# A change to a kernel

A Trainium2 kernel in raw Bass. Each change is traced through the code before it is run; then its result is given, and at the end why.

## The inputs

The reference program's inputs, by name, type and shape:

~~~text
x: float32 [4, 256, 256]
ctx_2048: float32 [4, 64, 256]
mask_BxS2_ik0: int32 [4, 64]
mask_Bx1xSxS2_ff0: float32 [4, 1, 256, 64]
mask_BxS2_bf1: bool [4, 64]
L0_xattn_q_w: float32 [256, 256]
L0_xattn_q_b: float32 [256]
L0_xattn_kv_w: float32 [256, 512]
L0_xattn_kv_b: float32 [512]
L0_xattn_out_w: float32 [256, 256]
L0_xattn_out_b: float32 [256]
L0_xattn_postnorm_w: float32 [256]
L0_xattn_mlp_w1: float32 [256, 1024]
L0_xattn_mlp_b1: float32 [1024]
L0_xattn_mlp_w2: float32 [1024, 256]
L0_xattn_mlp_b2: float32 [256]
L1_xattn_Wq: float32 [256, 256]
L1_xattn_bq: float32 [256]
L1_xattn_Wk: float32 [256, 64]
L1_xattn_bk: float32 [64]
L1_xattn_Wv: float32 [256, 64]
L1_xattn_bv: float32 [64]
L1_xattn_Wo: float32 [256, 256]
L1_xattn_bo: float32 [256]
L1_xattn_gamma: float32 [256]
L1_xattn_beta: float32 [256]
L2_xattn_ln1_scale: float32 [256]
L2_xattn_ln1_offset: float32 [256]
L2_xattn_wq1: float32 [256, 2048]
L2_xattn_bq1: float32 [2048]
L2_xattn_wk1: float32 [256, 2048]
L2_xattn_bk1: float32 [2048]
L2_xattn_wv1: float32 [256, 2048]
L2_xattn_bv1: float32 [2048]
L2_xattn_wo1: float32 [2048, 256]
L2_xattn_bo1: float32 [256]
L2_xattn_bias_k1: float32 [1, 1, 16, 128]
L2_xattn_bias_v1: float32 [1, 1, 16, 128]
L2_xattn_ln2_scale: float32 [256]
L2_xattn_ln2_offset: float32 [256]
L2_xattn_wq2: float32 [256, 2048]
L2_xattn_bq2: float32 [2048]
L2_xattn_wk2: float32 [256, 2048]
L2_xattn_bk2: float32 [2048]
L2_xattn_wv2: float32 [256, 2048]
L2_xattn_bv2: float32 [2048]
L2_xattn_wo2: float32 [2048, 256]
L2_xattn_bo2: float32 [256]
L2_xattn_bias_k2: float32 [1, 1, 16, 128]
L2_xattn_bias_v2: float32 [1, 1, 16, 128]
L2_xattn_ln_mlp_scale: float32 [256]
L2_xattn_ln_mlp_offset: float32 [256]
L2_xattn_w_fc1: float32 [256, 1024]
L2_xattn_b_fc1: float32 [1024]
L2_xattn_w_fc2: float32 [1024, 256]
L2_xattn_b_fc2: float32 [256]
L3_xattn_ln1_w: float32 [256]
L3_xattn_ln1_b: float32 [256]
L3_xattn_q_w: float32 [256, 256]
L3_xattn_q_b: float32 [256]
L3_xattn_k_w: float32 [256, 256]
L3_xattn_k_b: float32 [256]
L3_xattn_v_w: float32 [256, 256]
L3_xattn_v_b: float32 [256]
L3_xattn_cproj_w: float32 [256, 256]
L3_xattn_cproj_b: float32 [256]
L3_xattn_ln2_w: float32 [256]
L3_xattn_ln2_b: float32 [256]
L3_xattn_fc_w: float32 [256, 1024]
L3_xattn_fc_b: float32 [1024]
L3_xattn_proj_w: float32 [1024, 256]
L3_xattn_proj_b: float32 [256]
~~~

## The kernel

This version passes the check below. Parts that the changes do not touch are left out, as marked.

~~~python
from contextlib import ExitStack
import concourse.bass as bass
from concourse import mybir
P = 128
B, S, D, T = 4, 256, 256, 64
NQ = B * S // P
NC = D // P
F = 4 * D
NF = F // P
H2, DH2 = 16, 128
# ... lines 11 to 16 stand in the diff
ALU = mybir.AluOpType
ACT = mybir.ActivationFunctionType
AX = mybir.AxisListType.X
# ... lines 20 to 22 left out
COLUMNS = [
# ... lines 24 to 37 left out
        self.filled, self.drained = filled, drained
# ... lines 39 to 42 left out
    def take(self, key, drains=1, among=(0, 1, 2)):
        s = next(x for x in self.order if x in among)
        before = self.owed[s]
# ... lines 46 to 51 left out
    def slot(self, key):
        return self.tiles[key][0]
    def full(self, key):
        s, n, _ = self.tiles[key]
        return self.filled[s], n
    def empty(self, key):
        s, _, n = self.tiles[key]
        return self.drained[s], n
def build(nc, t, out):
    ctx = ExitStack()
    with ctx:
        def sb(name, shape, dt=F32):
            return ctx.enter_context(nc.sbuf_tensor(name, shape, dt))
        def sem(name):
            return ctx.enter_context(nc.semaphore(name))
        wide_ps = ctx.enter_context(nc.psum_tensor("wide_ps", [P, 3, 1024], F32))
        narrow_ps = ctx.enter_context(nc.psum_tensor("narrow_ps", [P, 2, 512], F32))
        wide = Ring([sem(f"wide{i}_filled") for i in range(3)], [sem(f"wide{i}_drained") for i in range(3)])
        narrow = Ring([sem(f"narrow{i}_filled") for i in range(2)], [sem(f"narrow{i}_drained") for i in range(2)])
        ident = sb("ident", [P, P])
# ... lines 72 to 89 stand in the diff
        mv = sb("mv", [P, NQ, 2])
        veps = sb("veps", [P, NQ])
        rstd = sb("rstd", [P, NQ])
        scoresb = sb("scoresb", [P, 3, 16 * 65])
# ... lines 94 to 98 left out
        probsbT = sb("probsbT", [16, 2, P])
        mx = sb("mx", [P, 3, 16])
        sums = sb("sums", [P, 3, 16])
# ... lines 102 to 107 stand in the diff
        headbuf = sb("headbuf", [P, 1568])
        heads = headbuf[:].rearrange("p (a n) -> p a n", a=2)
        kT2 = headbuf[:, 0:NC * KEYS0].rearrange("p (c n) -> p c n", c=NC)
# ... lines 111 to 113 left out
        w0 = wstream
# ... lines 115 to 122 left out
        v_w1 = wsmall[:, 640:768].rearrange("p (c n) -> p c n", c=NC)
        out_w1 = wsmall[:, 768:1280].rearrange("p (c n) -> p c n", c=NC)
        vpad1 = region[:, 0:8192].rearrange("p (b r n) -> p b r n", b=B, r=16)
        kbd1 = region[:, 8192:16384].rearrange("p (c b h k) -> p c b h k", c=NC, b=B, h=16)
        G = region[:, 0:NC * H2 * NK2].rearrange("p (c h k) -> p c h k", c=NC, h=H2)
        VW = region[:, 8224:8224 + 8192].rearrange("p (b r n) -> p b r n", b=B, r=8)
        cB = xq[:, 0:H2 * NK2].rearrange("p (h k) -> p h k", h=H2)
# ... lines 130 to 133 left out
        proj_w3 = wstream[:, 6144:8192].rearrange("p (c n) -> p c n", c=NF)
        w3 = [wsmall[:, i * 512:(i + 1) * 512].rearrange("p (c n) -> p c n", c=NC) for i in range(4)]
# ... lines 136 to 142 stand in the diff
        link_pool = sem("pool_step")
        cols_zeroed = sem("cols_zeroed")
        stat_ready = sem("stat_ready")
        rstd_ready = sem("rstd_ready")
        xn_ready = sem("xn_ready")
        x2_ready = sem("x2_ready")
        row_added = sem("row_added")
        vzero = sem("vpad_zeroed")
        kbd_ready = sem("kbd_ready")
        vpad_ready = sem("vpad_ready")
        wk_ready = sem("wk_replicated")
        ctxd_ready = sem("ctx_doubled")
        max_ready = sem("max_ready")
        shifted = sem("scores_shifted")
        exp_done = sem("exp_done")
        rcp_ready = sem("rcp_ready")
        prob_ready = sem("probs_normalized")
        bias_key = sem("bias_key_copied")
        hot_ready = sem("bias_values_spread")
        ring_used = sem("ring_chunk_used")
        stored = sem("out_stored")
# ... lines 164 to 170 stand in the diff
        def column(name, i=0):
            r = colrow[name][0] + i
            return col[:, r // P, r % P:r % P + 1]
        def row(name):
            i = ROWS.index(name)
            return rows[:, i, :]
        units0 = [(b, q, r) for b in range(B) for q in range(2) for r in range(8)]
        units1 = [(q, c) for q in range(NQ) for c in range(NC)]
        units2 = [(q,) for q in range(NQ)]
        units3 = [(q,) for q in range(NQ)]
        base = {}
# ... lines 182 to 194 stand in the diff
            return bass.AP(tensor=a.tensor, offset=a.offset, ap=[list(a.ap[0])] + [list(d) for d in dims])
        def colrange(name):
# ... lines 197 to 200 left out
        def _(pe):
            mm = nc.tensor.matmul
            def take_wide(key, drains=1, among=(0, 1, 2)):
                s, before = wide.take(key, drains, among)
                if before:
                    pe.wait_ge(wide.drained[s], before)
                return wide_ps[:, s, :], wide.filled[s]
            def take_narrow(key, drains=1):
                s, before = narrow.take(key, drains)
                if before:
                    pe.wait_ge(narrow.drained[s], before)
                return narrow_ps[:, s, :], narrow.filled[s]
# ... lines 213 to 223 left out
            def norm_turn(k):
                turn(("ln", k), xn, lambda q: pe.wait_ge(xn_ready, k * NQ + q + 1), 2)
# ... lines 226 to 252 left out
            def project(layer, q, w, aokeys):
                ps, filled = take_narrow(("proj", layer, q))
                for key in aokeys:
                    pe.wait_ge(*narrow.empty(key))
# ... lines 257 to 259 left out
            def turn_probs(u):
                ps, filled = take_wide(("T", u), among=TURNS)
                pe.wait_ge(prob_ready, probcount[u + 1])
                n = 5 if u < len(units0) else 8
# ... lines 264 to 275 stand in the diff
            ps, filled = take_wide("ctxT")
            for c in range(NC):
                for j in range(2):
# ... lines 279 to 284 stand in the diff
            pe.wait_ge(ctxd_ready, 1)
            def keys0(b):
                ps, filled = take_wide(("k0", b), 2)
# ... lines 288 to 336 left out
            for step in range(-3, n0 + 2):
# ... lines 338 to 343 left out
                if 0 <= step - 1 < n0:
                    values0(step - 1)
# ... lines 346 to 371 stand in the diff
                if i == 0:
                    pe.wait_ge(*wide.empty(("q", 1, 0)))
                    pe.wait_ge(*wide.empty(("q", 1, 1)))
                    pe.wait_ge(kbd_ready, 2 * B + 2)
# ... lines 376 to 406 left out
            def head_products2(a, h):
# ... lines 408 to 420 left out
                for kc in range(NC):
                    m = nc.tensor.transpose(ps[:, 512 + kc * P:512 + (kc + 1) * P], wq[:, kc, o:o + P], ident[:])
                m.then_inc(filled, 1)
# ... lines 424 to 429 stand in the diff
                    hb = heads[:, h % 2, :]
                    ps, filled = take_wide(("G", a, h))
                    pe.wait_ge(*wide.empty(("kvq", a, h)))
                    pe.wait_ge(bias_key, a * H2 + h + 1)
# ... lines 434 to 465 left out
            def attend2(a):
                u0 = base["2a" if a == 0 else "2b"]
                for h in range(H2):
                    pe.wait_ge(*wide.empty(("G", a, h)))
                for step in range(-3, NQ + 1):
                    if 0 <= step < NQ:
                        turn_probs(u0 + step)
# ... lines 473 to 480 stand in the diff
                            m = nc.tensor.transpose(ps[0:16, P:2 * P], probsb[:, (u0 + step) % 2, :], ident[:])
                        m.then_inc(filled, 1)
                    if step >= 1:
                        q = step - 1
                        u = u0 + q
                        ps, filled = take_narrow(("proj", 2 + a, q))
                        pe.wait_ge(*wide.empty(("T", u)))
                        pe.wait_ge(*narrow.empty(("X", a, q)))
                        if q == 0:
                            for r in range(8):
                                pe.wait_ge(*wide.empty(("VW", a, r)))
                        for r in range(8):
                            mm(ps[:, 0:D], probsT[:, u % 2, r * P:(r + 1) * P], VW[:, q // 2, r, :],
                               start=r == 0, stop=False)
                        mm(ps[:, 0:D], probsbT[:, u % 2, :], vwb[:, :], start=False, stop=True).then_inc(filled, 1)
            precompute2(0)
# ... lines 497 to 509 stand in the diff
                ps, filled = take_wide(("S", base["3"] + q), among=SCORES)
                if q == 0:
                    pe.wait_ge(*wide.empty(("q", 3, 0)))
                    pe.wait_ge(*wide.empty(("q", 3, 1)))
                    pe.wait_ge(kbd_ready, 2 * B + 4)
# ... lines 515 to 542 left out
        def _(sp):
# ... lines 544 to 582 left out
            sp.dma_start(*halves(fc1_w2, t["L2_xattn_w_fc1"])).then_inc(load["mlp2"], 16)
            sp.dma_start(*halves(fc2_w2, t["L2_xattn_w_fc2"])).then_inc(load["mlp2"], 16)
            sp.wait_ge(*wide.full(("VW", 1, 7)))
            sp.dma_start(*halves(fc_w3, t["L3_xattn_fc_w"])).then_inc(load["mlp3"], 16)
            sp.dma_start(*halves(proj_w3, t["L3_xattn_proj_w"])).then_inc(load["mlp3"], 16)
            for q in range(NQ):
                sp.wait_ge(*narrow.empty(("down", 2, q)))
                sp.dma_start(out.rearrange("b (h p) d -> p (b h) d", p=P)[:, q, :], xB[:, q, :]).then_inc(stored, 16)
            sp.wait_ge(stored, 16 * NQ)
        @block.scalar
# ... lines 593 to 599 stand in the diff
                if name in ("L0_k_b", "L0_v_b"):
                    src = t["L0_xattn_kv_b"].rearrange("(r p two) -> two r p", r=2, two=2)[int(name == "L0_v_b")]
                    load_rows(name, src, apart=True)
                elif name in ("L1_bk", "L1_bv"):
                    r, _ = colrow[name]
                    for c in range(NC):
                        src = t[key].rearrange("(k d) -> k d", d=8)[4 * c:4 * c + 4].unsqueeze(1).broadcast_to([4, 4, 8]).unsqueeze(0)
                        act.dma_start(colraw[r % P + c:r % P + c + 1, r // P, :].rearrange("p (a b c) -> p a b c", a=4, b=4),
                                      src).then_inc(load["cols"], 16)
# ... lines 609 to 612 left out
            def evac(dst, src, ring, key, **kw):
                nc.scalar.activation(dst, src, ACT.Identity, **kw).then_inc(ring.drained[ring.slot(key)], 1)
# ... lines 615 to 619 left out
            def norm_turned(k, w, b):
                for half in range(2):
                    key = (("ln", k), half)
                    act.wait_ge(*wide.full(key))
                    for c in range(NC):
                        kw = {"scale": column(w, c)}
                        if b:
                            kw["bias"] = column(b, c)
                        evac(actT[:, c, half * 512:(half + 1) * 512],
                             wide_ps[:, wide.slot(key), c * 512:(c + 1) * 512], wide, key, **kw)
# ... lines 630 to 657 left out
            def exp0(u):
                key = ("S", u)
                act.wait_ge(max_ready, u + 1)
                if u >= 3:
                    act.wait_ge(prob_ready, probcount[u - 2])
                for i in range(2):
                    nc.scalar.activation(scoresb[:, u % 3, i * KEYS0:(i + 1) * KEYS0],
                                         wide_ps[:, wide.slot(key), i * 512:i * 512 + KEYS0], ACT.Exp,
                                         scale=1.0 / 16, bias=mx[:, u % 3, i:i + 1],
                                         accum_out=sums[:, u % 3, i:i + 1]).then_inc(wide.drained[wide.slot(key)], 1)
            def exp(u, n):
                act.wait_ge(shifted, shiftcount[u + 1])
                nc.scalar.activation(scoresb[:, u % 3, 0:n], scoresb[:, u % 3, 0:n], ACT.Exp).then_inc(exp_done, 1)
            def attended(layer, q, c, vb):
# ... lines 672 to 683 stand in the diff
            for step in range(-2, n0 + 2):
                if step - 2 >= 0 and units0[step - 2][2] % 4 == 3:
                    b, q, r = units0[step - 2]
                    attended(0, 2 * b + q, r // 4, "L0_v_b")
                if 0 <= step < n0:
                    probs_turned(step)
                if step + 2 < n0:
# ... lines 691 to 706 stand in the diff
                    attended(1, *units1[step - 2], "L1_bv")
                if 0 <= step < n1:
                    probs_turned(base["1"] + step)
                if step + 2 < n1:
                    exp(base["1"] + step + 2, 1024)
            def head2(a, h):
                key = ("kvq", a, h)
                act.wait_ge(*wide.full(key))
                ps = wide_ps[:, wide.slot(key), :]
                hb = heads[:, h % 2, :]
                evac(hb[:, 0:256], ps[:, 0:256], wide, key, bias=column(f"L2_bk{a + 1}", h))
                evac(hb[:, 257:513], ps[:, 256:512], wide, key, bias=column(f"L2_bv{a + 1}", h))
                nc.scalar.copy(hb[:, 256:257], column(f"L2_bias_k{a + 1}", h)).then_inc(bias_key, 1)
# ... lines 720 to 730 stand in the diff
                    if h % 2 == 1:
                        key = ("VW", a, h // 2)
                        act.wait_ge(*wide.full(key))
                        evac(VW[:, :, h // 2, :], wide_ps[:, wide.slot(key), :].rearrange("p (b n) -> p b n", b=B), wide, key)
            def attend2(a):
                u0 = base["2a" if a == 0 else "2b"]
                for step in range(-2, NQ):
                    if step >= 0:
                        probs_turned(u0 + step)
                    if step + 2 < NQ:
                        exp(u0 + step + 2, 16 * 65)
            precompute2(0)
# ... lines 743 to 753 stand in the diff
                if step >= 2:
                    key = ("ao", 3, step - 2)
                    act.wait_ge(*narrow.full(key))
                    for c in range(NC):
                        evac(qT[:, c, qoff(step - 2)], narrow_ps[:, narrow.slot(key), c * P:(c + 1) * P], narrow, key,
                             bias=column("L3_v_b", c))
# ... lines 760 to 766 left out
        def _(dve):
            v = nc.vector
            chain = [0]
            def link(ins):
# ... lines 771 to 799 stand in the diff
                key = ("S", u)
                dve.wait_ge(*wide.full(key))
                dve.wait_ge(prob_ready, probcount[u - 2])
                s3 = scoresb[:, u % 3, 0:16 * n_scores].rearrange("p (h k) -> p h k", h=16)
                v.scalar_tensor_tensor(out=s3[:, :, 0:T], in0=wide_ps[:, wide.slot(key), :].rearrange("p (h k) -> p h k", h=16),
                                       scalar=scale, in1=addend, op0=ALU.mult, op1=ALU.add
# ... lines 806 to 812 stand in the diff
                s3 = scoresb[:, u % 3, 0:16 * n_scores].rearrange("p (h k) -> p h k", h=16)
                link(v.tensor_reduce(sums[:, u % 3, :], s3, AX, ALU.add))
                v.reciprocal(rcp[:, u % 3, :], sums[:, u % 3, :]).then_inc(rcp_ready, 1)
            v.memset(colraw[:].rearrange("p a b -> p (a b)"), 0.0).then_inc(cols_zeroed, 1)
            link(v.memset(bvhot[:].rearrange("p a b -> p (a b)"), 0.0))
            dve.wait_ge(load["masks"], 48)
# ... lines 819 to 835 left out
            def front0(u):
                b, q, r = units0[u]
                key = ("S", u)
                dve.wait_ge(*wide.full(key))
# ... lines 840 to 844 left out
                link(v.tensor_reduce(mx[:, u % 3, 4:6], ps[:, :, 0:KEYS0], AX, ALU.max))
                v.tensor_scalar(mx[:, u % 3, 0:2], mx[:, u % 3, 4:6], -1.0 / 16, None, ALU.mult).then_inc(max_ready, 1)
# ... lines 847 to 867 stand in the diff
            for b in range(B):
                for c in range(NC):
                    for i in range(2):
                        dst = diagonal(region, b * 2048 + c * 1024 + 8 * i, [(288, 4), (144, 2), (1, 8)])
                        src = ps[:, b * 64 + c * 32:b * 64 + (c + 1) * 32].rearrange("p (k d) -> p k d", d=8).unsqueeze(2).broadcast_to([P, 4, 2, 8])
# ... lines 873 to 889 stand in the diff
                ps = wide_ps[:, wide.slot(key), :]
                v.tensor_copy(heads[:, h % 2, 513:769], ps[:, 512:768]).then_inc(wide.drained[wide.slot(key)], 1)
                v.tensor_tensor(vwb[:, :], ps[0:16, 768:1024], vwb[:, :], ALU.add
                                ).then_inc(wide.drained[wide.slot(key)], 1)
            def precompute2(a):
# ... lines 895 to 898 left out
                for h in range(H2):
# ... lines 900 to 902 left out
                    key = ("G", a, h)
# ... lines 904 to 944 stand in the diff
            for b in range(B):
                for i in range(2):
                    dst = diagonal(region, 12288 + b * 1024 + 16 * i, [(512, NC), (P + 32, 4), (1, 16)])
# ... lines 948 to 965 stand in the diff
            chain = [0]
            def link(ins):
                chain[0] += 1
                ins.then_inc(link_pool, 1)
                pool.wait_ge(link_pool, chain[0])
            def head_mask(tile, width, heads_):
                link(g.memset(tile[:], 1.0))
                link(g.affine_select(out=tile[:], in_=tile[:], compare_op=ALU.is_ge, fill=0.0, base=0,
# ... lines 974 to 986 stand in the diff
                g.tensor_tensor(s3, s3, mx[:, u % 3, :].unsqueeze(2).broadcast_to([P, 16, n_scores]), ALU.subtract
                                ).then_inc(shifted, 1)
            def normalize(u, n_scores):
                pool.wait_ge(rcp_ready, u + 1)
                pool.wait_ge(*wide.full(("T", u - 2)))
                s3 = scoresb[:, u % 3, 0:16 * n_scores].rearrange("p (h k) -> p h k", h=16)
                g.tensor_tensor(probs[:, u % 2, :].rearrange("p (h k) -> p h k", h=16), s3[:, :, 0:T],
                                rcp[:, u % 3, :].unsqueeze(2).broadcast_to([P, 16, T]), ALU.mult).then_inc(prob_ready, 1)
                if n_scores > T:
                    g.tensor_tensor(probsb[:, u % 2, :], s3[:, :, T], rcp[:, u % 3, :], ALU.mult).then_inc(prob_ready, 1)
            def normalize0(u):
                pool.wait_ge(rcp_ready, u + 1)
                if u >= 2:
                    pool.wait_ge(*wide.full(("T", u - 2)))
                s3 = scoresb[:, u % 3, 0:2 * KEYS0].rearrange("p (i k) -> p i k", i=2)
                for lo, hi, o in ((0, S, 0), (S, KEYS0, 2 * S)):
                    n = hi - lo
                    g.tensor_tensor(probs[:, u % 2, o:o + 2 * n].rearrange("p (i k) -> p i k", i=2), s3[:, :, lo:hi],
                                    rcp[:, u % 3, 0:2].unsqueeze(2).broadcast_to([P, 2, n]), ALU.mult).then_inc(prob_ready, 1)
            def spread_keys0(b):
                pool.wait_ge(*wide.empty(("k0", b)))
                for c in range(NC):
                    g.tensor_tensor(kbd0[b % 2][:, c], kT2[:, c, :].unsqueeze(1).broadcast_to([P, 8, KEYS0]),
                                    head16[:].unsqueeze(2).broadcast_to([P, 8, KEYS0]), ALU.mult).then_inc(kbd_ready, 1)
            def spread_keys(layer, kbd, mask, heads_):
                pool.wait_ge(*wide.empty(("k", layer)))
                for c in range(NC):
                    g.tensor_tensor(kbd[:, c],
                                    kT2[:, c, 0:256].rearrange("p (b k) -> p b k", b=B).unsqueeze(2).broadcast_to([P, B, heads_, T]),
                                    mask[:].unsqueeze(1).unsqueeze(3).broadcast_to([P, B, heads_, T]), ALU.mult
                                    ).then_inc(kbd_ready, 1)
# ... lines 1018 to 1023 left out
            pool.wait_ge(*wide.empty("ctxT"))
# ... lines 1025 to 1027 left out
            for i in range(2):
                g.memset(vpad0[i], 0.0).then_inc(vzero, 1)
# ... lines 1030 to 1087 stand in the diff
    from concourse.bass_utils import run_bass_kernel_spmd
    nc = bacc.Bacc("TRN2", target_bir_lowering=False, num_devices=1)
# ... lines 1090 to 1100 left out
~~~

## The check

Each version is built for the chip and then run in the instruction-level simulator with its race detector on. The run must end, and the outputs must be finite and agree with the reference within bounds. A version can fail by a data race, a semaphore race, a deadlock, NaN or inf, wrong values, a read of memory that it has not written, or a refusal by the build. The simulator fills memory that was never written with NaN and refuses most reads of bytes that still belong to an earlier tile.

## Change 1, to the kernel above

~~~diff
--- before.py
+++ after.py
@@ -11,6 +11,7 @@
 NK2 = B * T + 1
 KEYS0 = S + T
 GROUP = 4
+TURN_AT = 4
 NEG0 = -1.0e30
 NEG3 = -3.4028234663852886e38
 SCORES, TURNS = (0, 1), (2,)
@@ -72,18 +73,17 @@
         head16 = sb("head16", [P, 8])
         head8 = sb("head8", [P, 16])
         mhalf = sb("mhalf", [P, 1])
-        colraw = sb("colraw", [P, 2, P])
-        col = sb("col", [P, 2, P])
+        col = sb("col", [P, 3, P])
         rows = sb("rows", [P, len(ROWS), D])
         mask0 = sb("mask0", [P, B, T])
         mask1 = sb("mask1", [P, NQ, T])
         mask3 = sb("mask3", [P, B, T])
         xq = sb("xq", [P, 4112])
-        xA = xq[:, 0:2048].rearrange("p (q d) -> p q d", q=NQ)
+        xA = xq[:, 2064:4112].rearrange("p (q d) -> p q d", q=NQ)
         xB = sb("xB", [P, NQ, D])
         xn = sb("xn", [P, NQ, D])
         actT = sb("actT", [P, NC, B * S])
-        qT = xq[:, 2048:4096].rearrange("p (c n) -> p c n", c=NC)
+        qT = xq[:, 0:2048].rearrange("p (c n) -> p c n", c=NC)
         ctxT = sb("ctxT", [P, NC, B * T])
         ctxD = sb("ctxD", [P, NC, B, 2, T])
         stats = sb("stats", [P, NQ, 6])
@@ -102,6 +102,7 @@
         rcp = sb("rcp", [P, 3, 16])
         wstream = sb("wstream", [P, 8192])
         wsmall = sb("wsmall", [P, 2048])
+        colraw = wsmall[:, 1280:1664].rearrange("p (a n) -> p a n", a=3)
         wkrep = sb("wkrep", [P, NC, NC, P])
         bvhot = sb("bvhot", [P, H2, H2])
         vwb = sb("vwb", [16, D])
@@ -136,7 +137,7 @@
         kbd3 = region[:, 8192:12288].rearrange("p (c b h k) -> p c b h k", c=NC, b=B, h=8)
         vpad3 = region[:, 12288:16384].rearrange("p (b r n) -> p b r n", b=B, r=8)
         load = {k: sem("loaded_" + k) for k in
-                ("x", "ctx", "cols", "rows", "masks", "w0", "mlp0", "w1", "w3", "mlp2", "mlp3")}
+                ("x", "ctx", "cols0", "cols", "rows", "masks", "w0", "mlp0", "w1", "w3", "mlp2", "mlp3")}
         ring_loaded = [sem("ring0_loaded"), sem("ring1_loaded")]
         consts = sem("consts_ready")
         link_dve = sem("dve_step")
@@ -164,7 +165,7 @@
         colrow = {}
         n = 0
         for name, k in COLUMNS:
-            if n // P != (n + k - 1) // P:
+            if n // P != (n + k - 1) // P or name == "L1_bq":
                 n = -(-n // P) * P
             colrow[name] = (n, k)
             n += k
@@ -182,13 +183,21 @@
         probcount = [0]
         shiftcount = [0]
         at = 0
-        LOADS = {"cols": len(COLUMNS) + 2}
+        LOADS = {"cols0": 5, "cols": len(COLUMNS) - 5 + 2}
         for name, us in (("0", units0), ("1", units1), ("2a", units2), ("2b", units2), ("3", units3)):
             base[name] = at
             at += len(us)
             for _ in us:
                 probcount.append(probcount[-1] + (1 if name in "13" else 2))
                 shiftcount.append(shiftcount[-1] + (name != "0"))
+        def done0(step):
+            return (step - 3) // 8 if 0 <= step - 3 < len(units0) and units0[step - 3][2] == 7 else None
+        def done1(step):
+            return units1[step - 3][0] if 0 <= step - 3 < len(units1) and units1[step - 3][1] == 1 else None
+        def done2(step):
+            return step - 2 if 0 <= step - 2 < NQ else None
+        def done3(step):
+            return step - 3 if 0 <= step - 3 < NQ else None
         qoff = lambda q: slice(q * P, (q + 1) * P)
         def diagonal(tile, offset, dims, width=None):
             a = tile[:, offset:offset + 1] if len(tile.shape) == 2 else tile[:].rearrange("p a b -> p (a b)")[:, offset:offset + 1]
@@ -264,12 +273,20 @@
                 for j in range(n):
                     m = nc.tensor.transpose(ps[:, j * P:(j + 1) * P], probs[:, u % 2, j * P:(j + 1) * P], ident[:])
                 m.then_inc(filled, 1)
+            def values_small(layer, wv, nv):
+                ps, filled = take_wide(("v", layer), 16 if layer == 1 else 8)
+                for b in range(B):
+                    for kc in range(NC):
+                        m = mm(ps[:, b * nv:(b + 1) * nv], ctxD[:, kc, b, :, :].rearrange("p a k -> p (a k)"),
+                               wv[:, kc, :], start=kc == 0, stop=kc == NC - 1)
+                m.then_inc(filled, 1)
+            def keys_small(layer, wk):
+                ps, filled = take_wide(("k", layer), 2)
+                for c in range(NC):
+                    for kc in range(NC):
+                        m = mm(ps[:, c * 256:(c + 1) * 256], wk(kc, c), ctxT[:, kc, :], start=kc == 0, stop=kc == NC - 1)
+                m.then_inc(filled, 1)
             pe.wait_ge(consts, 1)
-            pe.wait_ge(load["cols"], 16 * LOADS["cols"])
-            ps, filled = take_wide("cols")
-            for i in range(2):
-                m = nc.tensor.transpose(ps[:, i * P:(i + 1) * P], colraw[:, i, :], ident[:])
-            m.then_inc(filled, 1)
             pe.wait_ge(load["x"], 16)
             turn("x0T", xA)
             pe.wait_ge(load["ctx"], 16)
@@ -279,6 +296,9 @@
                     m = nc.tensor.transpose(ps[:, c * 256 + j * P:c * 256 + (j + 1) * P],
                                             xn[:, j, c * P:(c + 1) * P], ident[:])
             m.then_inc(filled, 1)
+            pe.wait_ge(load["cols0"], 16 * LOADS["cols0"])
+            ps, filled = take_wide("cols0")
+            nc.tensor.transpose(ps[:, 0:P], colraw[:, 0, :], ident[:]).then_inc(filled, 1)
             pe.wait_ge(load["w0"], 16 * 3)
             queries(0, q_w0, "x0T")
             pe.wait_ge(*wide.empty("ctxT"))
@@ -346,26 +366,20 @@
                 if step - 2 >= 0 and units0[step - 2][2] == 7:
                     q = (step - 2) // 8
                     project(0, q, out_w0, [("ao", 0, q, 0), ("ao", 0, q, 1)])
+            pe.wait_ge(load["cols"], 16 * LOADS["cols"])
+            ps, filled = take_wide("cols")
+            for i in range(2):
+                m = nc.tensor.transpose(ps[:, i * P:(i + 1) * P], colraw[:, 1 + i, :], ident[:])
+            m.then_inc(filled, 1)
+            pe.wait_ge(wk_ready, 2)
+            keys_small(1, lambda kc, c: wkrep[:, kc, c, :])
             norm_turn(0)
             pe.wait_ge(load["mlp0"], 32)
             mlp(0, 0, mlp_w1_0, mlp_w2_0)
             turn("x1T", xA, lambda q: pe.wait_ge(*narrow.empty(("down", 0, q))))
             pe.wait_ge(load["w1"], 16 * 4)
             queries(1, q_w1, "x1T")
-            def keys_small(layer, wk, wv, nv):
-                ps, filled = take_wide(("k", layer), 2)
-                for c in range(NC):
-                    for kc in range(NC):
-                        m = mm(ps[:, c * 256:(c + 1) * 256], wk(kc, c), ctxT[:, kc, :], start=kc == 0, stop=kc == NC - 1)
-                m.then_inc(filled, 1)
-                ps, filled = take_wide(("v", layer), 16 if layer == 1 else 8)
-                for b in range(B):
-                    for kc in range(NC):
-                        m = mm(ps[:, b * nv:(b + 1) * nv], ctxD[:, kc, b, :, :].rearrange("p a k -> p (a k)"),
-                               wv[:, kc, :], start=kc == 0, stop=kc == NC - 1)
-                m.then_inc(filled, 1)
-            pe.wait_ge(wk_ready, 2)
-            keys_small(1, lambda kc, c: wkrep[:, kc, c, :], v_w1, 64)
+            values_small(1, v_w1, 64)
             def scores1(i):
                 q, c = units1[i]
                 ps, filled = take_wide(("S", base["1"] + i), among=SCORES)
@@ -424,6 +438,8 @@
             def precompute2(a):
                 head_products2(a, 0)
                 for h in range(H2):
+                    if a == 1 and h == TURN_AT:
+                        norm_turn(3)
                     if h + 1 < H2:
                         head_products2(a, h + 1)
                     wo = weights2(a, h)[3]
@@ -473,8 +489,7 @@
                     if step + 3 < NQ:
                         scores2(a, step + 3)
                     if step < NQ:
-                        both = step >= 0 and step + 3 < NQ
-                        ps, filled = take_narrow(("X", a, step), 2 if both else 1)
+                        ps, filled = take_narrow(("X", a, step), int(step + 3 < NQ) + int(step >= 0))
                         if step + 3 < NQ:
                             m = scores2_bias(ps, step + 3)
                         if step >= 0:
@@ -497,13 +512,13 @@
             norm_turn(2)
             attend2(0)
             precompute2(1)
-            norm_turn(3)
             attend2(1)
+            pe.wait_ge(load["w3"], 64)
+            keys_small(3, lambda kc, c: w3[1][:, kc, c * P:(c + 1) * P])
+            values_small(3, w3[2], 256)
             norm_turn(4)
             pe.wait_ge(load["mlp2"], 32)
             mlp(1, 4, fc1_w2, fc2_w2)
-            pe.wait_ge(load["w3"], 64)
-            keys_small(3, lambda kc, c: w3[1][:, kc, c * P:(c + 1) * P], w3[2], 256)
             norm_turn(5)
             queries(3, w3[0], ("ln", 5))
             def scores3(q):
@@ -593,7 +608,8 @@
         def _(act):
             def load_rows(name, src, apart=False):
                 r, k = colrow[name]
-                act.dma_start(colraw[r % P:r % P + k, r // P, :], src, allow_slow_non_contiguous=apart).then_inc(load["cols"], 16)
+                act.dma_start(colraw[r % P:r % P + k, r // P, :], src, allow_slow_non_contiguous=apart
+                              ).then_inc(load["cols0" if name[:2] == "L0" else "cols"], 16)
             act.wait_ge(cols_zeroed, 1)
             for name, k in COLUMNS:
                 key = name[:3] + "xattn_" + name[3:]
@@ -672,12 +688,17 @@
                 key = ("ao", layer, q, c)
                 act.wait_ge(*narrow.full(key))
                 evac(qT[:, c, qoff(q)], narrow_ps[:, narrow.slot(key), 0:P], narrow, key, bias=column(vb, c))
-            act.wait_ge(*wide.full("cols"))
-            evac(col[:], wide_ps[:, wide.slot("cols"), 0:256].rearrange("p (a b) -> p a b", a=2), wide, "cols")
+            def keys_small(layer, kb):
+                key = ("k", layer)
+                act.wait_ge(*wide.full(key))
+                for c in range(NC):
+                    evac(kT2[:, c, 0:256], wide_ps[:, wide.slot(key), c * 256:(c + 1) * 256], wide, key, bias=column(kb, c))
             turned("x0T", actT)
             act.wait_ge(*wide.full("ctxT"))
             evac(ctxT[:], wide_ps[:, wide.slot("ctxT"), 0:512].rearrange("p (c n) -> p c n", c=NC), wide, "ctxT")
-            act.wait_ge(*wide.empty("cols"))
+            act.wait_ge(*wide.full("cols0"))
+            evac(col[:, 0, :], wide_ps[:, wide.slot("cols0"), 0:P], wide, "cols0")
+            act.wait_ge(*wide.empty("cols0"))
             queries(0, "L0_q_b")
             keys0(0)
             n0 = len(units0)
@@ -691,16 +712,14 @@
                     exp0(step + 2)
                 if 0 <= step < n0 and step % 16 == 4 and step // 16 + 1 < B:
                     keys0(step // 16 + 1)
+            act.wait_ge(*wide.full("cols"))
+            evac(col[:, 1:3, :], wide_ps[:, wide.slot("cols"), 0:256].rearrange("p (a b) -> p a b", a=2), wide, "cols")
+            act.wait_ge(*wide.empty("cols"))
+            keys_small(1, "L1_bk")
             norm_turned(0, "L0_postnorm_w", None)
             mlp(0, ACT.Gelu_apprx_tanh, "L0_mlp_b1")
             turned("x1T", actT)
             queries(1, "L1_bq")
-            def keys_small(layer, kb):
-                key = ("k", layer)
-                act.wait_ge(*wide.full(key))
-                for c in range(NC):
-                    evac(kT2[:, c, 0:256], wide_ps[:, wide.slot(key), c * 256:(c + 1) * 256], wide, key, bias=column(kb, c))
-            keys_small(1, "L1_bk")
             n1 = len(units1)
             for step in range(-2, n1 + 2):
                 if step - 2 >= 0:
@@ -720,11 +739,13 @@
             def precompute2(a):
                 head2(a, 0)
                 for h in range(H2):
+                    if a == 1 and h == TURN_AT:
+                        norm_turned(3, "L2_ln2_scale", "L2_ln2_offset")
                     if h + 1 < H2:
                         head2(a, h + 1)
                     key = ("cB", a, h)
                     act.wait_ge(*narrow.full(key))
-                    if a == 0 and h == 0:
+                    if a == 0 and h == 8:
                         act.wait_ge(xn_ready, 2 * NQ)
                     nc.scalar.mul(cB[:, h, :], narrow_ps[:, narrow.slot(key), 0:NK2], DH2 ** -0.5
                                   ).then_inc(narrow.drained[narrow.slot(key)], 1)
@@ -743,11 +764,10 @@
             norm_turned(2, "L2_ln1_scale", "L2_ln1_offset")
             attend2(0)
             precompute2(1)
-            norm_turned(3, "L2_ln2_scale", "L2_ln2_offset")
             attend2(1)
+            keys_small(3, "L3_k_b")
             norm_turned(4, "L2_ln_mlp_scale", "L2_ln_mlp_offset")
             mlp(1, ACT.Gelu, "L2_b_fc1")
-            keys_small(3, "L3_k_b")
             norm_turned(5, "L3_ln1_w", "L3_ln1_b")
             queries(3, "L3_q_b")
             for step in range(-2, NQ + 2):
@@ -771,29 +791,35 @@
                 chain[0] += 1
                 ins.then_inc(link_dve, 1)
                 dve.wait_ge(link_dve, chain[0])
-            def stat(k, q, src, ready, eps, rms):
-                ready(q)
+            def stat(k, q):
+                src, eps = NORMS[k]
                 link(v.bn_stats(stats[:, q, :], src[:, q, :]))
                 link(v.bn_aggr(mv[:, q, :], stats[:, q, :]))
-                if rms:
+                if k == 0:
                     link(v.scalar_tensor_tensor(out=mv[:, q, 1:2], in0=mv[:, q, 0:1], scalar=mv[:, q, 0:1],
                                                 in1=mv[:, q, 1:2], op0=ALU.mult, op1=ALU.add))
                 v.tensor_scalar_add(veps[:, q:q + 1], mv[:, q, 1:2], eps).then_inc(stat_ready, 1)
-            def norm(k, src, ready, eps, rms=False):
-                stat(k, 0, src, ready, eps, rms)
-                for q in range(NQ):
-                    if q + 1 < NQ:
-                        stat(k, q + 1, src, ready, eps, rms)
-                    dve.wait_ge(rstd_ready, k * NQ + q + 1)
-                    if rms:
-                        ins = v.tensor_scalar(xn[:, q, :], src[:, q, :], rstd[:, q:q + 1], None, ALU.mult)
-                    else:
-                        ins = v.tensor_scalar(xn[:, q, :], src[:, q, :], mv[:, q, 0:1], rstd[:, q:q + 1],
-                                              ALU.subtract, ALU.mult)
-                    ins.then_inc(xn_ready, 1)
+            def norm(k, q):
+                src, _ = NORMS[k]
+                dve.wait_ge(rstd_ready, k * NQ + q + 1)
+                if k == 0:
+                    ins = v.tensor_scalar(xn[:, q, :], src[:, q, :], rstd[:, q:q + 1], None, ALU.mult)
+                else:
+                    ins = v.tensor_scalar(xn[:, q, :], src[:, q, :], mv[:, q, 0:1], rstd[:, q:q + 1],
+                                          ALU.subtract, ALU.mult)
+                ins.then_inc(xn_ready, 1)
+            NORMS = [(xB, 1e-6), (xA, 1e-6), (xB, 1e-5), (xB, 1e-5), (xB, 1e-5), (xB, 1e-5), (xB, 1e-5)]
+            def stream_norm(k, q, before, key, dst, n):
+                if before is not None and k is not None:
+                    norm(k, before)
+                if q is not None:
+                    add_residual(key, dst, q, n)
+                    if k is not None:
+                        dve.wait_ge(*narrow.empty(key))
+                        stat(k, q)
             def add_residual(key, dst, q, n):
                 dve.wait_ge(*narrow.full(key))
-                dve.wait_ge(row_added, n)
+                dve.wait_ge(row_added, n * NQ + q + 1)
                 v.tensor_tensor(dst[:, q, :], narrow_ps[:, narrow.slot(key), 0:D], dst[:, q, :], ALU.add
                                 ).then_inc(narrow.drained[narrow.slot(key)], 1)
             def front(u, n, scale, addend, n_scores, bias=None):
@@ -806,7 +832,7 @@
                                        ).then_inc(wide.drained[wide.slot(key)], 1)
                 dve.wait_ge(*wide.empty(key))
                 if bias:
-                    bias(s3[:, :, T])
+                    dve.wait_ge(*narrow.empty(bias))
                 v.tensor_reduce(mx[:, u % 3, :], s3, AX, ALU.max).then_inc(max_ready, 1)
             def middle(u, n_scores):
                 dve.wait_ge(exp_done, shiftcount[u + 1])
@@ -847,21 +873,20 @@
             def middle0(u):
                 dve.wait_ge(*wide.empty(("S", u)))
                 v.reciprocal(rcp[:, u % 3, 0:2], sums[:, u % 3, 0:2]).then_inc(rcp_ready, 1)
-            dve.wait_ge(*wide.empty("cols"))
             values0(0)
             n0 = len(units0)
-            for step in range(-2, n0 + 3):
-                if step - 3 >= 0 and units0[step - 3][2] == 7:
-                    add_residual(("proj", 0, (step - 3) // 8), xB, (step - 3) // 8, 1)
+            for step in range(-2, n0 + 4):
                 if 0 <= step < n0:
                     middle0(step)
                 if step + 2 < n0:
                     front0(step + 2)
                 if 0 <= step < n0 and step % 16 == 4 and step // 16 + 1 < B:
                     values0(step // 16 + 1)
-            norm(0, xB, lambda q: dve.wait_ge(*narrow.empty(("proj", 0, q))), 1e-6, rms=True)
+                q = done0(step)
+                stream_norm(0, q, done0(step - 1), ("proj", 0, q), xB, 0)
+            dve.wait_ge(*wide.empty("cols"))
             for q in range(NQ):
-                add_residual(("down", 0, q), xA, q, 2)
+                add_residual(("down", 0, q), xA, q, 1)
             dve.wait_ge(*wide.full(("v", 1)))
             dve.wait_ge(vzero, 3)
             ps = wide_ps[:, wide.slot(("v", 1)), :]
@@ -873,17 +898,15 @@
                         v.tensor_copy(dst[64 * i:64 * i + 64], src[64 * i:64 * i + 64]
                                       ).then_inc(wide.drained[wide.slot(("v", 1))], 1)
             n1 = len(units1)
-            for step in range(-2, n1 + 3):
-                if step - 3 >= 0 and units1[step - 3][1] == 1:
-                    q = units1[step - 3][0]
-                    add_residual(("proj", 1, q), xA, q, 3)
+            for step in range(-2, n1 + 4):
                 if 0 <= step < n1:
                     middle(base["1"] + step, T)
                 if step + 2 < n1:
                     q, c = units1[step + 2]
                     front(base["1"] + step + 2, 1024, 8 ** -0.5,
                           mask1[:, q, :].unsqueeze(1).broadcast_to([P, 16, T]), T)
-            norm(1, xA, lambda q: dve.wait_ge(*narrow.empty(("proj", 1, q))), 1e-6)
+                q = done1(step)
+                stream_norm(1, q, done1(step - 1), ("proj", 1, q), xA, 2)
             def head2(a, h):
                 key = ("kvq", a, h)
                 dve.wait_ge(*wide.full(key))
@@ -904,41 +927,44 @@
                     dve.wait_ge(*wide.full(key))
                     v.tensor_copy(G[:, :, h, :], wide_ps[:, wide.slot(key), :].rearrange("p (c n) -> p c n", c=NC)[:, :, 0:NK2]
                                   ).then_inc(wide.drained[wide.slot(key)], 1)
+                    if a == 0 and h >= 8:
+                        dve.wait_ge(x2_ready, h - 7)
+                        stat(2, h - 8)
+                        if h >= 9:
+                            norm(2, h - 9)
+                if a == 0:
+                    norm(2, NQ - 1)
             def attend2(a, rows_before):
                 u0 = base["2a" if a == 0 else "2b"]
-                for step in range(-2, NQ + 2):
-                    if 0 <= step - 1 < NQ:
+                for step in range(-2, NQ + 3):
+                    if step == -2:
+                        for h in range(H2 - 2, H2):
+                            dve.wait_ge(*narrow.empty(("cB", a, h)))
+                    if step - 1 < NQ:
                         key = ("X", a, step - 1)
                         dve.wait_ge(*narrow.full(key))
-                        v.tensor_copy(probsbT[:, (u0 + step - 1) % 2, :], narrow_ps[0:16, narrow.slot(key), P:2 * P]
-                                      ).then_inc(narrow.drained[narrow.slot(key)], 1)
-                    if step >= 2:
-                        add_residual(("proj", 2 + a, step - 2), xB, step - 2, rows_before)
+                        ps = narrow_ps[:, narrow.slot(key), :]
+                        if step + 2 < NQ:
+                            u = u0 + step + 2
+                            dve.wait_ge(prob_ready, probcount[u - 2])
+                            v.scalar_tensor_tensor(out=scoresb[:, u % 3, 0:16 * 65].rearrange("p (h k) -> p h k", h=16)[:, :, T],
+                                                   in0=ps[:, 0:16], scalar=DH2 ** -0.5, in1=cB[:, :, NK2 - 1],
+                                                   op0=ALU.mult, op1=ALU.add).then_inc(narrow.drained[narrow.slot(key)], 1)
+                        if step - 1 >= 0:
+                            v.tensor_copy(probsbT[:, (u0 + step - 1) % 2, :], ps[0:16, P:2 * P]
+                                          ).then_inc(narrow.drained[narrow.slot(key)], 1)
                     if 0 <= step < NQ:
                         middle(u0 + step, 65)
                     if step + 2 < NQ:
                         q = step + 2
                         b = q // 2
-                        if q == 0:
-                            for h in range(H2 - 2, H2):
-                                dve.wait_ge(*narrow.empty(("cB", a, h)))
-                        def bias(dst):
-                            key = ("X", a, step - 1)
-                            dve.wait_ge(*narrow.full(key))
-                            v.scalar_tensor_tensor(out=dst, in0=narrow_ps[:, narrow.slot(key), 0:16], scalar=DH2 ** -0.5,
-                                                   in1=cB[:, :, NK2 - 1], op0=ALU.mult, op1=ALU.add
-                                                   ).then_inc(narrow.drained[narrow.slot(key)], 1)
-                            dve.wait_ge(*narrow.empty(key))
-                        front(u0 + q, 1024, DH2 ** -0.5, cB[:, :, b * T:(b + 1) * T], 65, bias)
+                        front(u0 + q, 1024, DH2 ** -0.5, cB[:, :, b * T:(b + 1) * T], 65, ("X", a, step - 1))
+                    q = done2(step)
+                    stream_norm(3 + a, q, done2(step - 1), ("proj", 2 + a, q), xB, rows_before)
             precompute2(0)
-            norm(2, xB, lambda q: dve.wait_ge(x2_ready, q + 1), 1e-5)
-            attend2(0, 4)
+            attend2(0, 3)
             precompute2(1)
-            norm(3, xB, lambda q: dve.wait_ge(*narrow.empty(("proj", 2, q))), 1e-5)
-            attend2(1, 5)
-            norm(4, xB, lambda q: dve.wait_ge(*narrow.empty(("proj", 3, q))), 1e-5)
-            for q in range(NQ):
-                add_residual(("down", 1, q), xB, q, 6)
+            attend2(1, 4)
             dve.wait_ge(*wide.full(("v", 3)))
             dve.wait_ge(vzero, 4)
             ps = wide_ps[:, wide.slot(("v", 3)), :]
@@ -948,18 +974,19 @@
                     src = ps[:, b * 256:(b + 1) * 256].rearrange("p (c j two d) -> p c j two d", c=NC, two=2, d=16)[:, :, :, i, :]
                     v.tensor_copy(dst[64 * i:64 * i + 64], src[64 * i:64 * i + 64]
                                   ).then_inc(wide.drained[wide.slot(("v", 3))], 1)
-            norm(5, xB, lambda q: dve.wait_ge(*narrow.empty(("down", 1, q))), 1e-5)
-            for step in range(-2, NQ + 3):
-                if step >= 3:
-                    add_residual(("proj", 4, step - 3), xB, step - 3, 7)
+            for q in range(NQ):
+                stream_norm(5, q, q - 1 if q else None, ("down", 1, q), xB, 5)
+            norm(5, NQ - 1)
+            for step in range(-2, NQ + 4):
                 if 0 <= step < NQ:
                     middle(base["3"] + step, T)
                 if step + 2 < NQ:
                     q = step + 2
                     front(base["3"] + q, 1024, 0.25, mask3[:, q // 2, :].unsqueeze(1).broadcast_to([P, 16, T]), T)
-            norm(6, xB, lambda q: dve.wait_ge(*narrow.empty(("proj", 4, q))), 1e-5)
+                q = done3(step)
+                stream_norm(6, q, done3(step - 1), ("proj", 4, q), xB, 6)
             for q in range(NQ):
-                add_residual(("down", 2, q), xB, q, 8)
+                add_residual(("down", 2, q), xB, q, 7)
         @block.gpsimd
         def _(pool):
             g = nc.gpsimd
@@ -974,13 +1001,17 @@
                                      pattern=[[-width, heads_]], channel_multiplier=1))
                 link(g.affine_select(out=tile[:], in_=tile[:], compare_op=ALU.is_ge, fill=0.0, base=width - 1,
                                      pattern=[[width, heads_]], channel_multiplier=-1))
-            def add_row(dst, src, name):
-                g.tensor_tensor(dst, src, row(name).unsqueeze(1).broadcast_to([P, NQ, D]), ALU.add
-                                ).then_inc(row_added, 1)
-            def rstds(k):
-                for q in range(NQ):
-                    pool.wait_ge(stat_ready, k * NQ + q + 1)
-                    g.tensor_tensor(rstd[:, q:q + 1], veps[:, q:q + 1], mhalf[:], ALU.pow).then_inc(rstd_ready, 1)
+            def add_row(q, dst, src, name):
+                g.tensor_tensor(dst[:, q, :], src[:, q, :], row(name), ALU.add).then_inc(row_added, 1)
+            def rstd_of(k, q):
+                pool.wait_ge(stat_ready, k * NQ + q + 1)
+                g.tensor_tensor(rstd[:, q:q + 1], veps[:, q:q + 1], mhalf[:], ALU.pow).then_inc(rstd_ready, 1)
+            def stream_norm(k, q, before, name):
+                if q is not None:
+                    rstd_of(k, q)
+                if before is not None and name:
+                    pool.wait_ge(xn_ready, k * NQ + before + 1)
+                    add_row(before, xB, xB, name)
             def shift(u, n_scores):
                 pool.wait_ge(max_ready, u + 1)
                 s3 = scoresb[:, u % 3, 0:16 * n_scores].rearrange("p (h k) -> p h k", h=16)
@@ -1030,58 +1061,52 @@
             spread_keys0(0)
             pool.wait_ge(load["rows"], 16 * len(ROWS))
             pool.wait_ge(load["x"], 16)
-            add_row(xB[:], xA, "L0_out_b")
-            pool.wait_ge(row_added, 1)
-            pool.wait_ge(*wide.full(("x0T", 1)))
-            add_row(xA, xA, "L0_mlp_b2")
-            for step in range(len(units0)):
-                normalize0(step)
-                if step % 16 == 4 and step // 16 + 1 < B:
-                    spread_keys0(step // 16 + 1)
-            rstds(0)
+            for q in range(NQ):
+                add_row(q, xB, xA, "L0_out_b")
             pool.wait_ge(load["w1"], 64)
             for kc in range(NC):
                 g.tensor_copy(wkrep[:, kc].rearrange("p c (k r d) -> p (c k) r d", r=4, d=8),
                               k_w1[:, kc].rearrange("p (k d) -> p k d", d=8).unsqueeze(2).broadcast_to([P, 8, 4, 8])
                               ).then_inc(wk_ready, 1)
+            for step in range(len(units0) + 4):
+                if step < len(units0):
+                    normalize0(step)
+                if step == 0:
+                    pool.wait_ge(*wide.full(("x0T", 1)))
+                    pool.wait_ge(row_added, NQ)
+                    for q in range(NQ):
+                        add_row(q, xA, xA, "L0_mlp_b2")
+                if step % 16 == 4 and step // 16 + 1 < B:
+                    spread_keys0(step // 16 + 1)
+                stream_norm(0, done0(step), None, None)
+            spread_keys(1, kbd1, head8, 16)
             pool.wait_ge(*narrow.full(("down", 0, NQ - 1)))
             g.memset(region[:, 0:8192], 0.0).then_inc(vzero, 1)
             pool.wait_ge(*wide.full(("x1T", 1)))
-            add_row(xA, xA, "L1_bo")
-            spread_keys(1, kbd1, head8, 16)
-            def attend(first, n, n_scores):
-                for step in range(-2, n):
-                    if step >= 0:
+            for q in range(NQ):
+                add_row(q, xA, xA, "L1_bo")
+            def attend(first, n, n_scores, k, done, name):
+                for step in range(-2, n + 4):
+                    if 0 <= step < n:
                         normalize(first + step, n_scores)
                     if step + 2 < n:
                         shift(first + step + 2, n_scores)
-            attend(base["1"], len(units1), T)
-            rstds(1)
+                    stream_norm(k, done(step), done(step - 1), name)
+            attend(base["1"], len(units1), T, 1, done1, None)
             for q in range(NQ):
                 pool.wait_ge(xn_ready, NQ + q + 1)
                 link(g.tensor_tensor(xn[:, q, :], xn[:, q, :], row("L1_gamma"), ALU.mult))
                 g.tensor_tensor(xB[:, q, :], xn[:, q, :], row("L1_beta"), ALU.add).then_inc(x2_ready, 1)
-            rstds(2)
-            pool.wait_ge(xn_ready, 3 * NQ)
-            add_row(xB[:], xB[:], "L2_bo1")
-            attend(base["2a"], NQ, 65)
-            rstds(3)
-            pool.wait_ge(xn_ready, 4 * NQ)
-            add_row(xB[:], xB[:], "L2_bo2")
-            attend(base["2b"], NQ, 65)
+            for q in range(NQ + 1):
+                stream_norm(2, q if q < NQ else None, q - 1 if q else None, "L2_bo1")
+            attend(base["2a"], NQ, 65, 3, done2, "L2_bo2")
+            attend(base["2b"], NQ, 65, 4, done2, "L2_b_fc2")
             pool.wait_ge(*narrow.full(("proj", 3, NQ - 1)))
             g.memset(region[:, 12288:16384], 0.0).then_inc(vzero, 1)
-            rstds(4)
-            pool.wait_ge(xn_ready, 5 * NQ)
-            add_row(xB[:], xB[:], "L2_b_fc2")
             spread_keys(3, kbd3, head16, 8)
-            rstds(5)
-            pool.wait_ge(xn_ready, 6 * NQ)
-            add_row(xB[:], xB[:], "L3_cproj_b")
-            attend(base["3"], NQ, T)
-            rstds(6)
-            pool.wait_ge(xn_ready, 7 * NQ)
-            add_row(xB[:], xB[:], "L3_proj_b")
+            for q in range(NQ + 1):
+                stream_norm(5, q if q < NQ else None, q - 1 if q else None, "L3_cproj_b")
+            attend(base["3"], NQ, T, 6, done3, "L3_proj_b")
 def kernel(**inputs):
     import numpy as np
     import concourse.bacc as bacc
~~~

### Trace

1. Hunks in order.
 - `TURN_AT = 4` is added. `colraw` leaves its own tensor for `wsmall[:, 1280:1664]` with three pages, and `col` gets three pages. `xA` moves to `xq[:, 2064:4112]` and `qT` to `xq[:, 0:2048]`.
 - `load` gains `cols0`, `L1_bq` opens a new page, `LOADS` is split, and `done0..done3` are added.
 - PE: `keys_small` and `values_small` are split. `cols0` is transposed early, `cols` and layer 1 keys after layer 0's attention and before its MLP, `norm_turn(3)` inside `precompute2(1)`, and layer 3 keys and values before `norm_turn(4)`. The X drain count is rewritten.
 - ACT follows that order, and the `cB` guard moves from h 0 to h 8.
 - DVE: `stat` and `norm` run per row and are streamed. `row_added` counts rows, and the X bias is written before `middle`.
 - Pool: `add_row` is per row, `wkrep` is built before layer 0, `spread_keys(1)` runs before the `down` wait, and `rstd` is streamed.

2. Columns. The L0 names used are q_b, k_b, v_b, postnorm_w and mlp_b1, so five DMAs meet `16 * 5`. Each remaining name gives one, and `L1_bk`, `L1_bv` give NC = 2 each, hence `len(COLUMNS) - 5 + 2`. The memset line still covers `colraw[:]`, now 384 adjacent columns, and ACT waits on `cols_zeroed` before loading. Rows without data are therefore zero, not unwritten. The early readers `L0_q_b` and `L0_v_b` come after `act.wait_ge(*wide.empty("cols0"))`. Page 1 and 2 readers follow the `cols` evacuation and its self wait. SBUF shrinks: `colraw` frees 1024 bytes and `col` grows by 512.

3. Does `colraw` meet weights in `wsmall`? Layer 1's printed views end at 1280. `w3[2]` and `w3[3]` cover 1024:2048, and `w3[1]` also overwrites `v_w1` and `out_w1`. A w3 load must therefore follow layer 1's last projection, which PE issues after the `cols` transposes. The SP lines for w1 and w3 are left out.

4. `xq` overlay. `cB` row h covers 257h to 257h+257. Rows 0 to 7 end at 2056, below 2064, so they meet only `qT`. Row 8 covers 2056:2313 and meets `xA`, and there `act.wait_ge(xn_ready, 2 * NQ)` = 16 shows that all of norm 1's reads are done. Can `cB` row 0 overwrite `qT` under layer 1's projections? ACT waits for `("cB", 0, 0)`, a later PE product, and the Trainium skill (TensorE) says MATMULs start and complete in program order. Closed.

5. `row_added`. Pool's order gives L0_out_b 1..8, L0_mlp_b2 9..16, L1_bo 17..24, L2_bo1 25..32, L2_bo2 33..40, L2_b_fc2 41..48, L3_cproj_b 49..56, L3_proj_b 57..64. The DVE arguments n = 0,1,2,3,4,5,6,7 give n*8+q+1, which match. `xA` is changed in layer 0 only after `x0T` full and `row_added >= NQ`, so Pool's own reads into `xB` have finished.

6. Layer 0 streaming. `done0` gives q at step 8q+10: step 10 is q 0, step 66 is q 7. DVE runs to step 67 and there does norm(0,7); Pool also runs to 67. Is there a cycle at step 10? DVE waits for `("proj",0,0)`, which PE makes at its step 9. That needs probabilities through step 9, already normalized by Pool before it blocks after `normalize0(10)` on `stat_ready`. S(12), taken at PE step 9, needs S(10) drained, and `exp0(10)` at ACT step 8 does that. DVE then posts stat 1, Pool writes `rstd`, and DVE at step 11 runs `norm(0,0)`. No cycle.

7. Is `xn` still holding the context when norm 0 writes it? DVE has consumed score tiles issued after PE's `ctxT` transposes, so those reads are over. Later norms: norm 1 follows `norm_turn(0)`. Norm 2 row q waits for `x2_ready`, posted after Pool's reads of that row. Norm 3 follows `norm_turn(2)`, norm 4 follows `norm_turn(3)`, and so on, each through a later PE product.

8. Norm 2 inside `precompute2(0)`. h=8 does stat 0; h=9 waits for x2_ready 2, does stat 1, then norm 0; h=15 does stat 7 and norm 6; norm 7 follows. Pool has first to finish the eight x2 rows, which need only norm 1. It then alternates `rstd_of(2,q)` with the xn wait for q-1. DVE posts stat q before it norms q-1, for which rstd already exists. No circle.

9. Layer 1 streaming: `done1` gives q at step 2q+4, last 18, and norm at 19 = n1+3, inside both ranges. PE's needs at step s-1 are again served by DVE steps up to s-2 and Pool's normalize(s-1).

10. `attend2`. X indices run -3..7. The drain count is 1 for -3..-1, 2 for 0..4, and 1 for 5..7. DVE at step -2 handles X(-3) with the bias only; step 1 handles X(0) with both; step 8 handles X(7) with the transpose only. Counts match. At a middle step t the bias writes score slot (u0+t+2)%3 after `probcount[u-2]`, which covers unit u0+t-1, the slot's former user, including its bias probability. The reduction waits for `narrow.empty(bias)` and the S drain. The `cB` waits now sit at step -2, before the first bias.

11. Deadlock in the same loop? At DVE step t, norm(t-3) needs rstd made by Pool at t-1, and the residual t-2 needs PE step t-1. PE there needs normalize(t-1), X(t-2) drained at DVE t-1, and proj(t-3) drained at DVE t-1. Pool at step t waits for norm(t-3), which DVE runs first, with stat(t-2) following. But Pool calls `rstd_of` for t-2 before its xn wait; both come from that one DVE step, so neither blocks the other. The last norm is at step NQ+2, inside the range. `probsbT` for unit t-1 replaces t-3, whose projection the residual at DVE step t-1 has already seen.

12. `norm_turn(3)` at h=4. PE has issued kvq 4, G 3, VW 1; ACT has run head2(4), cB 3, VW 1; DVE runs its own head2(4) and G 3. These drain the slots that the two halves take. ACT drains the halves before head2(5), as PE takes kvq 5 after them. `actT` readers of `attend2(0)` precede on PE. The xn count of 32 is reached when DVE leaves `attend2(0)`.

13. Moved keys. `spread_keys(1)` writes `region[:, 8192:16384]` after `("k",1)` is drained; PE made that after every layer 0 score and value product. Does MLP 0's hidden activation sit there? It needs NF*1024 = 8192 columns, and the memset of 0:8192 is the one held for the last `down`. The `12288:` memset is held only for `("proj", 3, NQ - 1)`, before MLP 1, which also points to 0:8192. The view itself is left out. Layer 3's `kbd3` lies above 8192, and its keys follow `attend2(1)`, so VW reads are done. `vzero` counts 3 and 4 and the 16 and 8 value drains still match.

14. `wkrep` now waits for w1 before Pool's first normalize. An SP load that waited on layer 0's end would hang. That order is left out; w1's printed views are in `wsmall`, apart from `w0 = wstream`, so nothing printed asks for such a wait.

15. Weighing: no printed line breaks a count, an order or an overlay. The riskiest new access is `cB` row 8 over `xA`, closed by `if a == 0 and h == 8` with `xn_ready, 2 * NQ` and the gap 2056 to 2064. The unseen risk is when w1 is loaded. The forecast is that the version passes.

Verdict before the run: it passes the check (chance of passing: 80 in 100).

### Result

The version passed the check.

## Why change 1 passed

A near version failed with a data race:

~~~text
PsumBankConflict: PSUM bank conflict (core 0): DVE READ(narrow_ps) and the earlier Activation READ(narrow_ps) both use PSUM bank 7, partitions 0-31, and nothing orders them: the earlier instruction is Activation instruction #412 and engine DVE is only synchronized with Activation instructions through #410.
Prior Instruction I-4626 : ACT TensorCopy wait:S[narrow1_filled]>=38 out=[dt.float32@probsbT_set:[[256, 16], [1, 128]]] in=[dt.float32@narrow_ps_set+640:[[1024, 16], [1, 128]]]  update:S[bias_probs_copied]++1
[cut]
~~~

From that version to this one (the hunks that bear on the fault; 3 others are left out):

~~~diff
--- before.py
+++ after.py
@@ -490,8 +489,6 @@
                     if step + 3 < NQ:
                         scores2(a, step + 3)
-                    if step >= 1:
-                        pe.wait_ge(bias_turned, a * NQ + step)
                     if step < NQ:
-                        ps, filled = take_narrow(("X", a, step), int(step + 3 < NQ))
+                        ps, filled = take_narrow(("X", a, step), int(step + 3 < NQ) + int(step >= 0))
                         if step + 3 < NQ:
                             m = scores2_bias(ps, step + 3)
@@ -762,7 +759,4 @@
                     if step >= 0:
                         probs_turned(u0 + step)
-                        act.wait_ge(*narrow.full(("X", a, step)))
-                        nc.scalar.copy(probsbT[:, (u0 + step) % 2, :], narrow_ps[0:16, narrow.slot(("X", a, step)), P:2 * P]
-                                       ).then_inc(bias_turned, 1)
                     if step + 2 < NQ:
                         exp(u0 + step + 2, 16 * 65)
@@ -944,4 +938,20 @@
                 u0 = base["2a" if a == 0 else "2b"]
                 for step in range(-2, NQ + 3):
+                    if step == -2:
+                        for h in range(H2 - 2, H2):
+                            dve.wait_ge(*narrow.empty(("cB", a, h)))
+                    if step - 1 < NQ:
+                        key = ("X", a, step - 1)
+                        dve.wait_ge(*narrow.full(key))
+                        ps = narrow_ps[:, narrow.slot(key), :]
+                        if step + 2 < NQ:
+                            u = u0 + step + 2
+                            dve.wait_ge(prob_ready, probcount[u - 2])
+                            v.scalar_tensor_tensor(out=scoresb[:, u % 3, 0:16 * 65].rearrange("p (h k) -> p h k", h=16)[:, :, T],
+                                                   in0=ps[:, 0:16], scalar=DH2 ** -0.5, in1=cB[:, :, NK2 - 1],
+                                                   op0=ALU.mult, op1=ALU.add).then_inc(narrow.drained[narrow.slot(key)], 1)
+                        if step - 1 >= 0:
+                            v.tensor_copy(probsbT[:, (u0 + step - 1) % 2, :], ps[0:16, P:2 * P]
+                                          ).then_inc(narrow.drained[narrow.slot(key)], 1)
                     if 0 <= step < NQ:
                         middle(u0 + step, 65)
@@ -949,15 +959,5 @@
                         q = step + 2
                         b = q // 2
-                        if q == 0:
-                            for h in range(H2 - 2, H2):
-                                dve.wait_ge(*narrow.empty(("cB", a, h)))
-                        def bias(dst):
-                            key = ("X", a, step - 1)
-                            dve.wait_ge(*narrow.full(key))
-                            v.scalar_tensor_tensor(out=dst, in0=narrow_ps[:, narrow.slot(key), 0:16], scalar=DH2 ** -0.5,
-                                                   in1=cB[:, :, NK2 - 1], op0=ALU.mult, op1=ALU.add
-                                                   ).then_inc(narrow.drained[narrow.slot(key)], 1)
-                            dve.wait_ge(*narrow.empty(key))
-                        front(u0 + q, 1024, DH2 ** -0.5, cB[:, :, b * T:(b + 1) * T], 65, bias)
+                        front(u0 + q, 1024, DH2 ** -0.5, cB[:, :, b * T:(b + 1) * T], 65, ("X", a, step - 1))
                     q = done2(step)
                     stream_norm(3 + a, q, done2(step - 1), ("proj", 2 + a, q), xB, rows_before)
~~~

The place that could most easily have broken is the narrow `("X", a, step)` tile in `attend2`. From step 0 to 4, PE fills it with two things under one `filled` increment: the bias scores in `ps[:, 0:16]`, and the turned bias probabilities in `ps[0:16, P:2 * P]`.

In the near version two engines emptied it. ACT's `nc.scalar.copy(probsbT…)` waited on `narrow.full(("X", a, step))`, and DVE's `bias` waited on the same count. Neither waited for the other. The message names that ACT copy: `out` is `probsbT_set`, and `in` is at +640 = 512 + 128, slot 1. It sets the copy against a DVE read of bank 7, partitions 0-31. DVE was synchronized with Activation only through #410, and the copy is #412. The DVE instruction is not printed; it is likely the bias read of the same tile.

The passing version puts both reads on DVE, one after the other, so no second engine reads the tile. The count `int(step + 3 < NQ) + int(step >= 0)` makes PE wait for both drains before reusing the slot.

The deciding rule is in the message and on the Trainium skill's PSUM page: two engines in one bank and quadrant collide, reads against reads and disjoint columns included. The kernel before the change already had both reads on DVE.

On a chip. No chip run of this version is shown, and a pass in the simulator leaves that open.

The trace in hindsight. The forecast was right. Step 10 decided it for the tile the near version broke: it placed both X readers on DVE and recounted the drains 1, 2, 1 over -3..-1, 0..4 and 5..7, which agree with the code. It did not ask whether a second engine reads that bank, so the bank rule itself went untested.



Step 3 left the SP load order open, step 13 the hidden activation's view, and step 14 the w1 load; step 6 relied on partly unprinted PE lines. The pass settles these for the simulator's run only.

To carry over. When the reads of one PSUM tile are divided between ACT and DVE, or brought together, check that something orders the two engines in that bank and quadrant, even for reads of disjoint columns, and that the slot's drain count equals the increments its readers post and that these cover all the reads.
